# A change to a kernel

A Trainium2 kernel in Tile for eight cores. Each change is traced through the code before it is run; then its result is given, and at the end why.

## The inputs

From the reference program:

~~~python
kernel_name = 'mk_conv_preact_d2_conv_nchw256_cc35da'
~~~

The reference program's inputs, by name, type and shape, before any split over the cores:

~~~text
x: bfloat16 [8, 256, 64, 64]
L0_conv_w_qkv: bfloat16 [768, 256, 1, 1]
L0_conv_w_dw: bfloat16 [768, 1, 5, 5]
L0_conv_w_pw: bfloat16 [768, 8, 1, 1]
L0_conv_w_proj: bfloat16 [256, 512, 1, 1]
L1_conv_qkv_w: bfloat16 [768, 256]
L1_conv_out_w: bfloat16 [256, 256]
L1_conv_proj_lw: bfloat16 [64, 64]
L1_conv_proj_lb: bfloat16 [64]
~~~

## The kernel

This version passes the check below. Parts that the changes do not touch are left out, as marked.

~~~python
from contextlib import ExitStack
import concourse.bass as bass
import concourse.tile as tile
from concourse import mybir
from concourse.masks import make_identity
BF = mybir.dt.bfloat16
F32 = mybir.dt.float32
U32 = mybir.dt.uint32
AF = mybir.ActivationFunctionType
ALU = mybir.AluOpType
AX = mybir.AxisListType
PSUM = bass.MemoryType.PSUM
DRAM = bass.MemoryType.DRAM
class Evac:
    def __init__(self, nc, act_every=2):
        self.nc = nc
        self.load = [0.0, 0.0]
    def pick(self, cols):
        d = self.load[0] + cols / 0.96 + 130
        a = self.load[1] + cols / 1.2 + 200
        if d <= a:
            self.load[0] = d
            return 0
        self.load[1] = a
        return 1
    def add(self, eng, ns):
        self.load[eng] += ns
    def cols(self, ap):
        n = 1
        for s in ap.shape[1:]:
            n *= s
        return n
    def copy(self, out, in_):
        if self.pick(self.cols(in_)) == 0:
            self.nc.vector.tensor_copy(out, in_)
        else:
            self.nc.scalar.activation(out, in_, AF.Copy)
    def relu(self, out, in_):
        if self.pick(self.cols(in_)) == 0:
            self.nc.vector.tensor_scalar_max(out, in_, 0.0)
        else:
            self.nc.scalar.activation(out, in_, AF.Relu)
def bcast(ap, dims):
    return ap
def group_norm(nc, ev, pool, pspool, src, dst, gmat, tag):
    st = pool.tile([128, 2, 8, 6], F32, name=tag + "st")
    mv = pool.tile([128, 2, 2], F32, name=tag + "mv")
    for t in range(2):
        for k in range(8):
            nc.vector.bn_stats(st[:, t, k, :], src[:, t, k * 512:(k + 1) * 512])
        nc.vector.bn_aggr(mv[:, t, :], st[:, t, :, :].rearrange("p a b -> p (a b)"))
    return gn_finish(nc, pool, pspool, mv, gmat, tag)
def gn_finish(nc, pool, pspool, mv, gmat, tag, moments=None):
    s = moments
    if s is None:
        s = pool.tile([128, 2, 2], F32, name=tag + "s")
# ... lines 57 to 59 left out
    gp = pspool.tile([128, 512], F32, name=tag + "gp", tag="mm")
    nc.tensor.matmul(gp[:, 0:4], gmat[:], s[:].rearrange("p a b -> p (a b)"), start=True, stop=True)
    g = pool.tile([128, 2, 2], F32, name=tag + "g")
    nc.vector.tensor_copy(g[:].rearrange("p a b -> p (a b)"), gp[:, 0:4])
    sc = pool.tile([128, 2], F32, name=tag + "sc")
    bi = pool.tile([128, 2], F32, name=tag + "bi")
    var = pool.tile([128, 2], F32, name=tag + "var")
# ... lines 67 to 72 left out
def load_wT(nc, ev, pool, pspool, ident, src_rows, nrow_tiles, ncol_tiles, dst, tag):
    for t in range(nrow_tiles):
        w = pool.tile([128, ncol_tiles * 128], BF, name=tag + "w", tag="wload", bufs=3)
        for po, n, ap in src_rows(t):
            nc.sync.dma_start(out=w[po:po + n, :], in_=ap)
        pt = pspool.tile([128, 4, 128], BF, name=tag + "pt", tag="mm")
        for c in range(ncol_tiles):
            nc.tensor.transpose(pt[:, c, :], w[:, c * 128:(c + 1) * 128], ident[:])
        ev.copy(dst[:, 0:ncol_tiles, t * 128:(t + 1) * 128], pt[:, 0:ncol_tiles, :])
PITCH = 16
ROWS = 68
PH = PITCH * ROWS
QP = 4 * PH
def stage_l0(tc, nc, ev, ins, cst, x, x1, gst):
# ... lines 87 to 89 left out
    with (
        tc.tile_pool(name="l0w", bufs=1) as wp,
        tc.tile_pool(name="l0d", bufs=1, space=DRAM) as dp,
        tc.tile_pool(name="l0o", bufs=1) as op_,
    ):
        wqkvT = wp.tile([128, 2, 768], BF, name="wqkvT")
        wprojT = wp.tile([128, 4, 256], BF, name="wprojT")
        aggq = op_.tile([128, 8, 1024], BF, name="aggq")
        qr = op_.tile([128, 2, QP], BF, name="qr")
        a1 = op_.tile([128, 2, 256], BF, name="a1")
        irep8 = op_.tile([128, 128, 8], BF, name="irep8")
        nc.gpsimd.tensor_copy(irep8[:], ident[:].unsqueeze(2).to_broadcast([128, 128, 8]))
        with (
            tc.tile_pool(name="l0a", bufs=1) as ap_,
            ExitStack() as banks,
        ):
            ps = banks.enter_context(tc.tile_pool(name="l0ps", bufs=6, space=PSUM))
            pkv = banks.enter_context(tc.tile_pool(name="l0kv", bufs=1, space=PSUM))
            dwt = ap_.tile([128, 6, 25], BF, name="dwt")
            pwt = ap_.tile([128, 6, 8], BF, name="pwt")
# ... lines 110 to 115 left out
            wraw = ap_.tile([128, 6, 256], BF, name="wraw", tag="wraw", bufs=1)
# ... lines 117 to 120 left out
            wpraw = ap_.tile([128, 2, 512], BF, name="wpraw")
            nc.sync.dma_start(out=wpraw[:], in_=ins["L0_conv_w_proj"][:, :, 0, 0].rearrange("(t q) c -> q t c", q=128))
            for t in range(6):
                pt = ps.tile([128, 2, 128], BF, name="wpt", tag="mm")
# ... lines 125 to 142 left out
            mom = ap_.tile([128, 2, 2], F32, name="mom1")
            st = ap_.tile([128, 12, 6], F32, name="g1st")
            mv = ap_.tile([128, 2, 2], F32, name="g1mv")
            acc = ap_.tile([128, 2], F32, name="g1acc")
# ... lines 147 to 150 left out
            junk = ap_.tile([128, 2048], BF, name="g1junk", tag="akv", bufs=2)
# ... lines 152 to 161 left out
            xn = ap_.tile([128, 2, 4096], BF, name="xn")
# ... lines 163 to 166 left out
            pwx = ap_.tile([128, 6, 2, 8], BF, name="pwx")
            for hh in range(2):
                nc.vector.tensor_scalar(pwx[:, :, hh, :], pwt[:], cst["parity"][:, hh:hh + 1], None, op0=ALU.mult)
            dwrep = ap_.tile([128, 48, 25], BF, name="dwrep")
            pwrep = ap_.tile([128, 48, 16], BF, name="pwrep")
            irep = ap_.tile([128, 8, 8, 16], BF, name="irep", tag="ln", bufs=1)
            nc.vector.tensor_copy(irep[:], ident[:].rearrange("p (s c) -> p s c", c=16).unsqueeze(2).to_broadcast([128, 8, 8, 16]))
            pwr = ap_.tile([128, 6, 8, 16], BF, name="pwr")
            nc.vector.tensor_copy(pwr[:], pwx[:].rearrange("p t a b -> p t (a b)").unsqueeze(2).to_broadcast([128, 6, 8, 16]))
            for t in range(6):
                pa = ps.tile([128, 512], F32, name="pa", tag="mm")
# ... lines 178 to 185 left out
            dall = ap_.tile([128, 240, 4], BF, name="dall")
            dv = dwrep[:].rearrange("p s (y d) -> p (s y) d", d=5)
            for wm in range(4):
                eng = nc.vector if wm < 3 else nc.gpsimd
                for dx in range(5):
# ... lines 191 to 193 left out
                    elif wm == 3:
                        dtmp = ap_.tile([128, 240], BF, name="dtmp", tag="dtmp", bufs=1)
# ... lines 196 to 200 left out
            qstore = dp.tile([6, 128, QP], BF, name="qstore")
            kv1 = pkv.tile([128, 2, 129], F32, name="kv1")
            kv2 = pkv.tile([128, 2, 129], F32, name="kv2")
            order = [4, 2, 5, 3, 0, 1]
            kvbufs = [ap_.tile([128, 512 + 2], BF, name=f"k1_{i}") for i in range(4)]
# ... lines 206 to 208 left out
            akv = [ap_.tile([128, 8, 4, 257], BF, name=f"akv{i}", tag="akv", bufs=2) for i in range(2)]
            for b in akv:
                nc.gpsimd.memset(b[:, :, :, 256:257], 1.0)
            qpt = [ap_.tile([128, QP], BF, name=f"qp{i}") for i in range(2)]
            def zero_pads(q):
                v = q.rearrange("p (f h b) -> p f h b", f=4, b=PITCH)
                nc.gpsimd.memset(v[:, :, 0:2, :], 0.0)
                nc.gpsimd.memset(v[:, :, 66:68, :], 0.0)
            wins = {}
            cws = {}
            def proj_tile(idx):
# ... lines 220 to 224 left out
                for ch in range(8):
                    pp = ps.tile([128, 512], F32, name="pp", tag="mm")
# ... lines 227 to 230 left out
                win = ap_.tile([128, 8, PH], BF, name="win", tag="win", bufs=2)
                for j in range(8):
                    ph = (j - 2) % 4
                    sh = (j - 2) // 4
                    src = qstore[t].rearrange("(s c) f -> c s f", c=16)
                    eng = nc.sync if j % 2 == 0 else nc.gpsimd
                    eng.dma_start(out=win[j * 16:(j + 1) * 16, :, :], in_=src[:, :, ph * PH + sh: ph * PH + PH + sh])
                wz = win[:].rearrange("p s (h b) -> p s h b", b=PITCH)
# ... lines 239 to 241 left out
                cw = ap_.tile([128, 8, 20, 16], BF, name="cw", tag="cw", bufs=2)
# ... lines 243 to 247 left out
            def conv_kv(idx):
# ... lines 249 to 253 left out
                for m in range(8):
                    pc = ps.tile([128, 512], F32, name="pc", tag="mm")
                    for s in range(8):
# ... lines 257 to 263 left out
                        if s == 3:
                            yield
                    o = dst[:, m, :, (0 if isk else 128):(128 if isk else 256)].rearrange("p w (s o) -> p s w o", s=8)
                    i = pc[:].rearrange("p (s w o) -> p s w o", s=8, w=4)
                    (ev.relu if isk else ev.copy)(o, i)
                    yield
            def CONVW(win, s, r0):
                return win[:, s, r0 * 16:(r0 + 8) * 16]
            def kv2_acc(half):
                b = akv[half]
                for m in range(8):
                    for w in range(4):
                        nc.tensor.matmul(kv2[:, half, :], b[:, m, w, 0:128], b[:, m, w, 128:257],
                                         start=(m == 0 and w == 0 and half == 0), stop=(m == 7 and w == 3), skip_group_check=True)
            def conv_q(t, nh):
                win, cw = wins[t], cws[t]
                wv = win[:].rearrange("p s (h b) -> p s h b", b=PITCH)
                for pr in range(4):
                    pc = ps.tile([128, 512], F32, name="pq", tag="mm")
# ... lines 283 to 293 left out
            def kv1_tiles(lo, hi):
                for t in range(lo, hi):
                    pk = ps.tile([128, 512], F32, name="pk", tag="mm")
                    for c in range(2):
                        nc.tensor.matmul(pk[:], xn[:, c, t * 128:(t + 1) * 128], wqkvT[:, c, 256:768], start=(c == 0), stop=(c == 1))
                    b = kvbufs[t % 4]
                    ev.relu(b[:, 0:256], pk[:, 0:256])
                    ev.copy(b[:, 256:514].rearrange("p (a v) -> p a v", a=2)[:, :, 0:128], pk[:, 256:512].rearrange("p (a v) -> p a v", a=2))
                    for hf in range(2):
                        nc.tensor.matmul(kv1[:, hf, :], b[:, hf * 128:(hf + 1) * 128], b[:, 256 + hf * 129:256 + (hf + 1) * 129],
                                         start=(t == 0 and hf == 0), stop=(t == 31), skip_group_check=True)
            def fold(kv, hf, woff, tag, dst):
                m1 = ap_.tile([128, 128], BF, name=tag + "m", tag="m1", bufs=2)
                nc.vector.tensor_tensor(m1[:], kv[:, hf, 0:128], mask8[:], op=ALU.mult)
                yield
                pt = ps.tile([128, 128], BF, name=tag + "t", tag="mm")
                nc.tensor.transpose(pt[:], m1[:], ident[:])
                m1T = ap_.tile([128, 128], BF, name=tag + "mT", tag="m1T", bufs=2)
                nc.vector.tensor_copy(m1T[:], pt[:])
                yield
                pa = ps.tile([128, 256], F32, name=tag + "a", tag="mm")
                nc.tensor.matmul(pa[:], m1T[:], wprojT[:, woff + hf, :], start=True, stop=True)
                ev.copy(dst, pa[:])
            def scaled(q, pr, direct):
                if direct:
                    nc.vector.tensor_tensor(q, q, pr[:], op=ALU.mult)
                else:
                    rb = ap_.tile([128, 512], BF, name="rb", tag="rb", bufs=2)
                    nc.scalar.activation(rb[:], pr[:], AF.Copy)
                    nc.vector.tensor_tensor(q, q, rb[:], op=ALU.mult)
            def branch1():
                ksc = ap_.tile([128, 2, 32], BF, name="ksc")
# ... lines 326 to 334 left out
                for bk in range(2):
                    rc = ap_.tile([128, 512], BF, name="rc1", tag="rc2", bufs=2)
                    rcs.append(rc)
                    pd = ps.tile([128, 512], F32, name="pd1", tag="mm")
# ... lines 339 to 342 left out
                    ln = ap_.tile([128, 512], F32, name="ln1", tag="ln", bufs=1)
# ... lines 344 to 346 left out
                for j in range(8):
                    for hf in range(2):
                        pr = ps.tile([128, 512], F32, name="pr1", tag="mm")
# ... lines 350 to 355 left out
            def branch2_w():
                a2 = ap_.tile([128, 2, 256], BF, name="a2")
                ks2 = ap_.tile([128, 2], BF, name="ks2")
# ... lines 359 to 361 left out
                irep2 = ap_.tile([128, 4, 2, 4, 16], BF, name="irep2")
                for tt in range(4):
                    nc.gpsimd.tensor_copy(irep2[:, tt, :, :, :], ident[:, tt * 32:(tt + 1) * 32].rearrange("p (s o) -> p s o", s=2).unsqueeze(2).to_broadcast([128, 2, 4, 16]))
                a2r = ap_.tile([128, 8, 256], BF, name="a2r")
                pk = ps.tile([128, 8], F32, name="pk2", tag="mm")
                for t in range(0, 8, 2):
                    pa = ps.tile([128, 2, 256], F32, name="pa2", tag="mm")
# ... lines 369 to 376 left out
                kr = ap_.tile([128, 8], F32, name="kr")
                nc.vector.tensor_copy(kr[:], pk[:])
                yield
                ksc2 = ap_.tile([128, 8, 32], BF, name="ksc2")
# ... lines 381 to 387 left out
            def branch2_q(nh):
                pd = ps.tile([128, 512], F32, name="pd2", tag="mm")
# ... lines 390 to 392 left out
                ln = ap_.tile([128, 512], F32, name="ln2", tag="ln", bufs=1)
                rc = ap_.tile([128, 512], BF, name="rc2", tag="rc2", bufs=2)
# ... lines 395 to 397 left out
                for t in range(8):
                    pr = ps.tile([128, 512], F32, name="pr2", tag="mm")
# ... lines 400 to 404 left out
            def final():
                def xview(t, mt, ph, nh):
                    return t[:, mt, :].rearrange("p (h b f) -> p f h b", f=4, b=16)[:, ph, nh * 32:(nh + 1) * 32, :]
                def rows32(pj, nh, wi, step):
                    for t in range(8):
                        for s2 in range(2):
                            for wp in range(2):
                                mt = s2 ^ step
                                r = slice(s2 * 64 + wp * 32, s2 * 64 + wp * 32 + 32)
                                nc.tensor.matmul(pj[wp][mt][:], a2z[r, wp * 2 + wi, t, mt * 128:(mt + 1) * 128], aggq[r, t, nh * 512:(nh + 1) * 512],
                                                 start=(step == 0 and t == 0), stop=(t == 7), tile_position=(r.start, 0), skip_group_check=True)
                def first(nh, wi):
                    pj = [[ps.tile([128, 512], F32, name=f"pj{mt}", tag="mm") for mt in range(2)] for _ in range(2)]
                    rows32(pj, nh, wi, 0)
                    for wp in range(2):
                        for mt in range(2):
                            p = pj[wp][mt][:].rearrange("p (h b) -> p h b", b=16)
                            nc.vector.tensor_tensor(p, p, xview(x, mt, wp * 2 + wi, nh), op=ALU.add)
                    return pj
                def second_a(nh, wi, pj):
                    for wp in range(2):
                        j = (wp * 2 + wi) * 2 + nh
                        for mt in range(2):
                            for k in range(2):
                                nc.tensor.matmul(pj[wp][mt][:], a1[:, k, mt * 128:(mt + 1) * 128], q1s[:, k, j * 512:(j + 1) * 512], start=False, stop=False, skip_group_check=True)
                def second_b(nh, wi, pj):
                    rows32(pj, nh, wi, 1)
                    for wp in range(2):
                        for mt in range(2):
                            if (nh, wi) != (1, 1):
                                copy(nh, wi, pj, wp, mt)
                def copy(nh, wi, pj, wp, mt):
                    nc.scalar.activation(xview(x1, mt, wp * 2 + wi, nh), pj[wp][mt][:].rearrange("p (h b) -> p h b", b=16), AF.Copy)
                def stats(nh, wi, pj):
                    last = (nh, wi) == (1, 1)
                    pairs = [(0, 0), (0, 1), (1, 0), (1, 1)]
                    def src(wp, mt):
                        return pj[wp][mt][:].rearrange("p (h b) -> p h b", b=16) if last else xview(x1, mt, wp * 2 + wi, nh)
                    for k in range(4):
                        wp, mt = pairs[k]
                        nc.vector.tensor_reduce(gst["xbp"][:, mt, wp * 2 + wi, nh * 32:(nh + 1) * 32], src(wp, mt), axis=AX.X, op=ALU.add)
                        wp, mt = pairs[(k + 2) % 4] if last else pairs[k]
                        j = (wp * 2 + wi) * 2 + nh
                        junk = ap_.tile([128, 32, 16], BF, name="junk", tag="junk", bufs=1)
                        nc.scalar.activation(junk[:], src(wp, mt), AF.Square, accum_out=gst["sq"][:, mt, j:j + 1])
# ... lines 450 to 460 left out
                mom = pool.tile([128, 2, 2], F32, name="mom")
# ... lines 462 to 476 left out
            def run(*gens):
                main, *side = gens
                for _ in main:
                    for g in side:
                        next(g, None)
                for g in side:
                    for _ in g:
                        pass
# ... lines 485 to 488 left out
            w2raw = ap_.tile([128, 6, 256], BF, name="w2raw", tag="wraw", bufs=1)
            nc.scalar.dma_start(out=w2raw[:], in_=ins["L1_conv_qkv_w"][:, :].rearrange("(t q) c -> q t c", q=128))
            for t in range(6):
                pt = ps.tile([128, 2, 128], BF, name="wpt2", tag="mm")
# ... lines 493 to 500 left out
            for t in range(2):
                pt = ps.tile([128, 4, 128], BF, name="wppt", tag="mm")
# ... lines 503 to 505 left out
            q1s = ap_.tile([128, 2, 4096], BF, name="q1s", tag="akv", bufs=2)
            run(conv_kv(3), branch1())
            kv2_acc(1)
            a2z = ap_.tile([128, 4, 8, 256], BF, name="a2z", tag="akv", bufs=2)
            def q0():
                for nh in range(2):
                    yield from conv_q(0, nh)
# ... lines 513 to 517 left out
            ps = banks.enter_context(tc.tile_pool(name="l0ps2", bufs=8, space=PSUM))
            final()
def make_consts(tc, nc, pool):
    c = {}
    ident = pool.tile([128, 128], BF, name="ident")
    make_identity(nc, ident[:])
    c["ident"] = ident
    eps15 = pool.tile([128, 1], F32, name="eps15")
    nc.vector.memset(eps15[:], 1e-15)
    c["eps15"] = eps15
    m8 = pool.tile([128, 128], F32, name="mask8")
# ... lines 529 to 533 left out
    g = pool.tile([128, 128], F32, name="gmat")
    nc.vector.tensor_scalar(g[:], m8[:], 0.125, None, op0=ALU.mult)
    c["gmat"] = g
    par = pool.tile([128, 2], F32, name="parity")
# ... lines 538 to 540 left out
    tp = pool.tile([128, 4, 5], BF, name="toep")
# ... lines 542 to 545 left out
    wm = pool.tile([128, 4], F32, name="wmask")
# ... lines 547 to 554 left out
def stage_l1(tc, nc, ev, ins, cst, x1, emit_out, gst):
    ident, iota64 = cst["ident"], cst["iota64"]
    with tc.tile_pool(name="l1o", bufs=1) as op_:
        kT = op_.tile([128, 2, 64, 64], BF, name="kT")
        ixk = op_.tile([128, 4, 2, 3, 2], U16, name="ixk")
        vsg = op_.tile([128, 2, 64, 64], BF, name="vsg")
        qc = op_.tile([128, 2, 4096], BF, name="qc")
        cq = op_.tile([128, 2, 4096], BF, name="cq")
        kqF = op_.tile([128, 8320], BF, name="kq")
        kq = kqF[:].rearrange("p (a n e) -> p a n e", a=2, e=65)
        ohb = op_.tile([128, 2, 2, 64, 6], BF, name="ohb")
        nc.gpsimd.memset(ohb[:], 0.0)
        wo2T = op_.tile([128, 2, 256], BF, name="wo2T")
        w2lT = op_.tile([128, 4, 256], BF, name="w2lT")
        bout = op_.tile([128, 2], F32, name="bout")
        ones = op_.tile([128, 64], BF, name="ones")
        sbias = op_.tile([128, 1], F32, name="sbias")
        flag = op_.tile([1, 1], I32, name="flag")
        nc.gpsimd.memset(sbias[:], 0.0)
        nc.gpsimd.memset(ones[:], 1.0)
        kg = op_.tile([128, 2, 3, 16, 2, 64], BF, name="kg")
        def mm_chain():
            last = [False]
            def mm(*args, **kw):
                m = nc.tensor.matmul(*args, start=True, stop=True, **kw)
                if last[0]:
                    tc.keep_in_program_order(m)
                last[0] = True
            return mm
        def gather_k(g, i, ordered=False):
            hp, t3 = i // 3, i % 3
            ic = nc.gpsimd.indirect_copy(kg[:, hp, t3, :, :, :].rearrange("p n c k -> p (n c) k").bitcast(F32),
                                    kT[:, hp, :, :].bitcast(F32), ixk[:, g, hp, t3, :], i_know_this_is_slow=True)
            if ordered:
                tc.keep_in_program_order(ic)
        def gather_v(g, vg, i, pg):
            mm = mm_chain()
            h2, e0 = i // 16, i % 16 * 4
            for ee in range(4):
                for tp in range(2):
                    mm(pg[tp * 64:(tp + 1) * 64, ee * 96:(ee + 1) * 96].rearrange("p (a n t) -> p a n t", a=2, n=16), vsg[:, h2, e0 + ee, :],
                       ohb[:, h2, :, g * 16:(g + 1) * 16, tp::2])
            ev.copy(vg[h2][:].rearrange("p a n t e -> p e (a n t)")[:, e0:e0 + 4, :], pg[:, 0:384].rearrange("p (e x) -> p e x", e=4))
        def scores(g, hp, n2, st, start):
            for np_ in range(2):
                n = g * 16 + np_ * 8 + n2
                for t3 in range(3):
                    o = (np_ * 3 + t3) * 64
                    for h2 in range(2):
                        r = slice(h2 * 64, (h2 + 1) * 64)
                        nc.tensor.matmul(st[h2][:, o:o + 64], kg[r, hp, t3, np_ * 8 + n2, :, :].rearrange("p a k -> p (a k)"),
                                         qc[r, hp, n * 64:(n + 1) * 64], start=start, stop=True, skip_group_check=True)
        def scores_T(g, hp, n2, kg, p1):
            for h2 in range(2):
                for np_ in range(2):
                    n = g * 16 + np_ * 8 + n2
                    nc.tensor.matmul(p1[h2][np_ * 64:(np_ + 1) * 64, 0:384].rearrange("p (t k) -> p t k", t=3), qc[h2 * 64:(h2 + 1) * 64, hp, n * 64:(n + 1) * 64],
                                     kg[h2 * 64:(h2 + 1) * 64, hp, :, np_ * 8 + n2, :, :].rearrange("p t c k -> p t (c k)"), start=True, stop=True)
        with (
            tc.tile_pool(name="l1a", bufs=1) as ap_,
            tc.tile_pool(name="l1d", bufs=1, space=DRAM) as dp,
            tc.tile_pool(name="l1ps", bufs=7, space=PSUM) as ps,
        ):
            sc, bi, xb = gst["sc"], gst["bi"], gst["xb"]
            xn = ap_.tile([128, 2, 4096], BF, name="xn2")
            for ch in range(8):
                for t in range(2):
# ... lines 622 to 624 left out
                    elif (ch, t) in ((4, 1), (5, 1)):
                        nc.scalar.activation(xn[:, t, o], x1[:, t, o], AF.Identity, bias=bi[:, t:t + 1], scale=sc[:, t:t + 1])
                    else:
                        nc.vector.tensor_scalar(xn[:, t, o], x1[:, t, o], sc[:, t:t + 1], bi[:, t:t + 1], op0=ALU.mult, op1=ALU.add)
            comp = ap_.tile([128, 2, 2, 64], BF, name="comp")
            nc.gpsimd.memset(comp[:], 0.0)
            kvbF = ap_.tile([128, 8320], BF, name="kvbT")
# ... lines 632 to 636 left out
            w2f = ap_.tile([128, 2, 512], F32, name="w2f", tag="wtmp")
            nc.gpsimd.tensor_copy(w2f[:], w2T[:, :, 0:512])
            def topk():
                pq = ps.tile([128, 4, 64], F32, name="pqb", tag="mm")
# ... lines 641 to 644 left out
                qkb = ap_.tile([128, 4, 64], F32, name="qkb", tag="qkb")
                nc.vector.tensor_copy(qkb[:], pq[:])
                yield
                scr = ap_.tile([64, 2, 2, 64], F32, name="scr")
                for h2 in range(2):
                    pss = ps.tile([128, 512], F32, name="pss", tag="mm")
# ... lines 651 to 654 left out
                mx8 = ap_.tile([64, 4, 8], F32, name="mx8")
                ix8 = ap_.tile([64, 4, 8], U32, name="ix8")
# ... lines 657 to 661 left out
                ixf = ap_.tile([64, 4, 8], F32, name="ixf")
                nc.vector.tensor_copy(ixf[:], ix8[:])
                oh = ap_.tile([64, 2, 6, 2, 64], BF, name="oh")
# ... lines 665 to 668 left out
                rx = ap_.tile([64, 2, 12], BF, name="rx")
                for c in range(2):
                    nc.vector.tensor_copy(rx[:, c, :].rearrange("p (j t) -> p j t", j=4), ixf[:, :, c:6:2])
                pix = ps.tile([128, 8, 12], F32, name="pix", tag="mm")
# ... lines 673 to 682 left out
                pt = ps.tile([128, 2, 6, 64], BF, name="poh", tag="mm")
# ... lines 684 to 691 left out
                cs = ap_.tile([128, 2, 64], F32, name="cs", tag="qkb")
# ... lines 693 to 699 left out
            vd = dp.tile([128, 2, 64, 64], BF, name="vd")
            kacc = ap_.tile([128, 16], F32, name="kacc")
            kvd = dp.tile([128, 2, 64, 65], BF, name="kvd")
            selq = ap_.tile([128, 16, 32], BF, name="selq")
# ... lines 704 to 707 left out
            identf = ap_.tile([128, 128], F32, name="identf")
            nc.gpsimd.tensor_copy(identf[:], ident[:])
            red = ap_.tile([128, 2], F32, name="red")
            nc.gpsimd.memset(red[:], 0.0)
            selk = kg[:].rearrange("p a t n c k -> p (a t n c k)")[0:64, 0:2048].rearrange("p (c g k n d) -> p c g k n d", c=2, g=8, k=8, n=8)
            def selk_part(k):
                if k == 0:
                    nc.gpsimd.memset(selk, 0.0)
                for c in range(2):
                    nc.gpsimd.tensor_copy(selk[:, c, :, k, :, c], ident[0:64, 0:64].rearrange("p (a b) -> p a b", b=8))
            def load_kvb(lo):
                for hp in range(2):
                    kv_dma[0] = nc.sync.dma_start(out=kvbT[hp * 64 + lo:hp * 64 + lo + 16, :, :], in_=kvd[:, hp, lo:lo + 16, :].rearrange("p m e -> m p e"))
                    tc.keep_in_program_order(kv_dma[0])
            kv_dma = [None]
            def tok_gen(mq):
                cks, v1s = {}, {}
                for st in range(16 + 2):
                    tp = st
                    if tp < 16:
                        def proj(name, o):
                            p = ps.tile([128, 8, 64], F32, name=name, tag="mm")
                            for i in range(2):
                                for c in range(2):
                                    t = tp * 2 + i
                                    nc.tensor.matmul(p[:, i * 4:(i + 1) * 4, :].rearrange("p a b -> p (a b)"), xn[:, c, t * 128:(t + 1) * 128], w2T[:, c, o:o + 256], start=(c == 0), stop=(c == 1))
                            return p
                        p1 = proj("p1", 256)
                        ck = ap_.tile([128, 8, 64], BF, name="ck", tag="ck", bufs=4)
                        if mq is None:
                            nc.scalar.activation(ck[:], p1[:], AF.Exp)
                        else:
                            mx = ap_.tile([128, 2, 8], F32, name="mx", tag="mx", bufs=2)
                            nc.vector.tensor_reduce(mx[:, 0, :], p1[:], axis=AX.X, op=ALU.max)
                            ks = ap_.tile([128, 8, 64], F32, name="ks", tag="wtmp")
# ... lines 743 to 748 left out
                        if mq is None:
                            junk = ap_.tile([128, 512], BF, name="junk", tag="junk", bufs=2)
# ... lines 751 to 753 left out
                        z = ap_.tile([128, 2, 8], F32, name="z", tag="z", bufs=3)
                        nc.vector.tensor_reduce(z[:, 0, :], ck[:], axis=AX.X, op=ALU.add)
                        nc.vector.reciprocal(z[:, 1, :], z[:, 0, :])
                        v1 = ap_.tile([128, 8, 65], BF, name="v1", tag="v1", bufs=4)
# ... lines 758 to 762 left out
                    if tp >= 0:
                        pkb = [ps.tile([128, 512], F32, name=f"pkb{b}", tag="mm") for b in range(2)]
# ... lines 765 to 782 left out
            psq = ps.tile([128, 512], F32, name="psq", tag="psq", bufs=1)
            def q_proj(ch, hp):
                pq_ = ps.tile([128, 512], F32, name="pqc", tag="mm")
                for c in range(2):
                    nc.tensor.matmul(pq_[:], w2T[:, c, hp * 128:(hp + 1) * 128], xn[:, c, ch * 512:(ch + 1) * 512], start=(c == 0), stop=(c == 1), skip_group_check=True)
                return pq_
            sqs = []
            def sq_sum(j):
                nc.tensor.matmul(psq[0:32, :], selq[:, j, :], sqs[j][:], start=(j == 0), stop=(j == 15), skip_group_check=True)
            def square(x):
                sq = ap_.tile([128, 512], BF, name="sq", tag="sq", bufs=5)
                tc.keep_in_program_order(nc.gpsimd.tensor_tensor(sq[:], x, x, op=ALU.mult))
                sqs.append(sq)
                if len(sqs) > 3:
                    sq_sum(len(sqs) - 4)
            def v_gen():
                for ch in range(8):
                    for hp in range(2):
                        pv = ps.tile([128, 512], F32, name="pvc", tag="mm")
                        for c in range(2):
                            nc.tensor.matmul(pv[:], w2T[:, c, 512 + hp * 128:512 + (hp + 1) * 128], xn[:, c, ch * 512:(ch + 1) * 512], start=(c == 0), stop=(c == 1))
                        ev.copy(vt[:, hp, ch * 512:(ch + 1) * 512], pv[:])
                        if ch % 2 and hp:
                            ms = slice(ch * 8 - 8, ch * 8 + 8)
                            tc.keep_in_program_order(nc.sync.dma_start(out=vd[:, :, ms, :].rearrange("p a m k -> p a (m k)"), in_=vt[:, :, ms.start * 64:ms.stop * 64]))
# ... lines 808 to 811 left out
            def k_gen():
                for hp in range(2):
                    for ch in range(8):
                        pk = ps.tile([128, 512], F32, name="pkc", tag="mm")
                        for c in range(2):
                            nc.tensor.matmul(pk[:], w2T[:, c, 256 + hp * 128:256 + (hp + 1) * 128], xn[:, c, ch * 512:(ch + 1) * 512], start=(c == 0), stop=(c == 1))
                        kv = kT[:, hp, ch * 8:(ch + 1) * 8, :].rearrange("p m k -> p (m k)")
                        ev.copy(kv, pk[:])
                        yield
# ... lines 821 to 835 left out
            for i in range(36):
                for gen, n, first, last in ((tg, 18, 0, 30), (qg, 17, 6, 36), (kgn, 16, 8, 36), (vg, 16, 4, 30), (tk, 9, 5, 20)):
                    for _ in range((max(min(i + 1, last) - first, 0) * n) // (last - first) - (max(min(i, last) - first, 0) * n) // (last - first)):
                        next(gen, None)
                if i < 8:
# ... lines 841 to 848 left out
            prd = ps.tile([128, 2, 128], F32, name="prd", tag="mm")
            for a in range(2):
                nc.tensor.matmul(prd[0:1, a, :], red[:, a:a + 1], identf[:], start=True, stop=True)
            rmx = ap_.tile([1, 2], F32, name="rmx")
            nc.vector.tensor_reduce(rmx[:], prd[0:1, :, :], axis=AX.X, op=ALU.max)
            unsafe = ap_.tile([1, 1], F32, name="unsafe")
            nc.vector.tensor_tensor(unsafe[:], rmx[:, 0:1], rmx[:, 1:2], op=ALU.mult)
            lim = ap_.tile([1, 2], F32, name="lim")
# ... lines 857 to 862 left out
            def comp_gen():
                for e0 in range(0, 65, 4):
                    ne = min(4, 65 - e0)
                    pcs = ps.tile([128, 4, 2, 64], F32, name="pcs", tag="mm")
                    for e in range(e0, e0 + ne):
                        for h2 in range(2):
                            nc.tensor.matmul(pcs[h2 * 64:(h2 + 1) * 64, e - e0, :, :], kvbT[:, h2 * 64:(h2 + 1) * 64, e], comp[:, h2, :, :], start=True, stop=True)
                    if e0 < 64:
                        ev.copy(kq[:, :, :, e0:e0 + 4].rearrange("p a n e -> p (a n) e"), pcs[:].rearrange("p e a n -> p (a n) e"))
                    else:
                        nc.vector.tensor_scalar(kq[:, :, :, 64], pcs[:, 0, :, :], 1e-6, None, op0=ALU.add)
                    yield
            last_dma = kv_dma[0].ins
            def out_weights():
                woT = ap_.tile([128, 4, 256], BF, name="woT")
                wor = ap_.tile([128, 2, 4, 64], BF, name="wor")
                nc.sync.dma_start(out=wor[:], in_=ins["L1_conv_out_w"][:, :].rearrange("(t q) (h e) -> q t h e", q=128, e=64))
                wod = ap_.tile([128, 2, 4, 2, 64], BF, name="wod")
                for u in range(2):
                    nc.gpsimd.tensor_copy(wod[:, :, :, u, :], wor[:])
                for t in range(2):
                    pt = ps.tile([128, 4, 128], BF, name="wopt", tag="mm")
# ... lines 885 to 887 left out
                    pt2 = ps.tile([128, 2, 128], BF, name="wopt2", tag="mm")
# ... lines 889 to 891 left out
                pl = ap_.tile([64, 2, 64], BF, name="pl")
                for u in range(2):
                    nc.sync.dma_start(out=pl[:, u, :], in_=ins["L1_conv_proj_lw"][:, :])
                lb = ap_.tile([64, 1], BF, name="lb")
                nc.sync.dma_start(out=lb[:], in_=ins["L1_conv_proj_lb"][:].unsqueeze(1))
                for h2 in range(2):
                    pw = ps.tile([128, 512], F32, name="pw2", tag="mm")
                    nc.tensor.matmul(pw[:], pl[:].rearrange("p a b -> p (a b)"), woT[0:64, h2 * 2:h2 * 2 + 2, :].rearrange("p a b -> p (a b)"), start=True, stop=True)
                    nc.scalar.copy(w2lT[:, h2 * 2:h2 * 2 + 2, :], pw[:].rearrange("p (a b) -> p a b", a=2))
                pb = ps.tile([128, 512], F32, name="pb2", tag="mm")
# ... lines 902 to 910 left out
            with tc.If(rv != 0):
                mq = ap_.tile([128, 128], BF, name="mq")
                mqT = ap_.tile([128, 128], BF, name="mqT")
                for _ in tok_gen(mq):
                    pass
                ptm = ps.tile([128, 128], BF, name="ptm", tag="mm")
# ... lines 917 to 928 left out
                osf = ap_.tile([128, 2, 2, 512], BF, name="osf", tag="osf", bufs=1)
                for g in (3, 2, 1, 0):
                    for i in range(6):
                        gather_k(g, i)
                    for i in range(32):
                        gather_v(g, vgf, i, ps.tile([128, 512], F32, name="pvf", tag="mm"))
                    for hp in range(2):
                        mxs = ap_.tile([128, 2, 64], F32, name="mxs", tag="mxs", bufs=1)
                        nc.gpsimd.memset(mxs[:], 0.0)
                        for n2 in range(8):
                            p1 = [ps.tile([128, 512], F32, name=f"p1m{h2}", tag="mm") for h2 in range(2)]
# ... lines 940 to 942 left out
                        mxb = ap_.tile([128, 128], BF, name="mxb", tag="mxb", bufs=1)
                        nc.vector.tensor_scalar(mxb[:], mxs[:].rearrange("p a b -> p (a b)"), -1.0, None, op0=ALU.mult)
                        pm = ps.tile([128, 128], BF, name="pm", tag="mm")
                        nc.tensor.transpose(pm[:], mxb[:], ident[:])
                        nm = ap_.tile([128, 128], BF, name="nm", tag="nm", bufs=1)
                        nc.vector.tensor_copy(nm[:], pm[:])
                        for n2 in range(8):
                            sf = [ps.tile([128, 512], F32, name=f"sf{h2}", tag="mm") for h2 in range(2)]
                            pf = [ap_.tile([128, 6, 64], BF, name=f"pf{h2}", tag="v1", bufs=4) for h2 in range(2)]
# ... lines 952 to 958 left out
                            od = [ps.tile([128, 512], F32, name=f"odf{k}", tag="mm") for k in range(2)]
# ... lines 960 to 965 left out
                            rf = ap_.tile([128, 128], F32, name="rf", tag="rf", bufs=1)
                            nc.vector.reciprocal(rf[:], od[0][:, 0:128])
                            nc.vector.tensor_tensor(osf[:, hp, :, n2 * 64:(n2 + 1) * 64], od[1][:, 0:128].rearrange("p (a q) -> p a q", a=2), rf[:].rearrange("p (a q) -> p a q", a=2), op=ALU.mult)
                    for mt in range(2):
                        for np_ in range(2):
                            fx = ps.tile([128, 512], F32, name="fx", tag="mm")
# ... lines 972 to 974 left out
                            nc.vector.tensor_tensor(xs, xs, fx[:], op=ALU.add)
                for lo in range(0, 64, 16):
                    load_kvb(lo)
                for _ in comp_gen():
                    pass
                nc.gpsimd.memset(qc[:], 0.0)
                nc.gpsimd.memset(sbias[:], -200.0)
        with (
            tc.tile_pool(name="l1m", bufs=1) as mp,
            tc.tile_pool(name="l1mps", bufs=8, space=PSUM) as ps,
        ):
            def T1(name):
                return ps.tile([128, 512], F32, name=name, tag="t")
            vgt, ptt, osb, olb, rbt = {}, {}, {}, {}, {}
            def gv(g, i):
                if i % 16 == 0:
                    vgt.setdefault(g, []).append(mp.tile([128, 2, 16, 3, 64], BF, name="vg", tag="vg", bufs=3))
                gather_v(g, vgt[g], i, T1("pgv"))
            def score(g, hp, n2):
                if n2 == 0:
                    ptt[g, hp] = [mp.tile([128, 6, 8, 64], BF, name=f"pT{h2}", tag="pT", bufs=4) for h2 in range(2)]
                st = [T1(f"st{h2}") for h2 in range(2)]
                scores(g, hp, n2, st, True)
                for h2 in range(2):
                    nc.scalar.activation(ptt[g, hp][h2][:, :, n2, :], st[h2][:, 0:384].rearrange("p (a q) -> p a q", a=6), AF.Exp, scale=0.125)
                    ev.add(1, 380)
            def score_half(g, hp, np_, pair):
                if np_ == 0 and pair == 0:
                    ptt[g, hp] = [mp.tile([128, 6, 8, 64], BF, name=f"pT{h2}", tag="pT", bufs=4) for h2 in range(2)]
                st = [T1(f"st{h2}") for h2 in range(2)]
                for k in range(2):
                    n2 = pair * 2 + k
                    n = g * 16 + np_ * 8 + n2
                    for t3 in range(3):
                        o = (k * 3 + t3) * 64
                        for h2 in range(2):
                            r = slice(h2 * 64, (h2 + 1) * 64)
                            nc.tensor.matmul(st[h2][:, o:o + 64], kg[r, hp, t3, np_ * 8 + n2, :, :].rearrange("p a k -> p (a k)"),
                                             qc[r, hp, n * 64:(n + 1) * 64], start=True, stop=True, skip_group_check=True)
                for h2 in range(2):
                    nc.scalar.activation(ptt[g, hp][h2][:, np_ * 3:(np_ + 1) * 3, pair * 2:pair * 2 + 2, :], st[h2][:, 0:384].rearrange("p (k t q) -> p t k q", k=2, t=3), AF.Exp, scale=0.125)
                    ev.add(1, 380)
            def recip(key, den):
                rb = mp.tile([128, 512], F32, name="rb", tag="rb", bufs=2)
                nc.scalar.activation(rb[:], den[:], AF.Ln)
                nc.scalar.activation(rb[:], rb[:], AF.Exp, scale=-1.0, bias=sbias[:] if key[0] == "s" else 0.0)
                ev.add(1, 980)
                rbt[key] = rb
            ckt = {}
            def weigh(g, hp):
                if hp:
                    ck = gst["w2T"][:].rearrange("p a b -> p (a b)")[:, 0:1024].rearrange("p (n q) -> p n q", q=64)
                else:
                    ck = gst["xbp"][:].rearrange("p a b c -> p (a b c)").bitcast(BF).rearrange("p (n q) -> p n q", q=64)
                nc.gpsimd.tensor_tensor(ck, cq[:, hp, g * 1024:(g + 1) * 1024].rearrange("p (n q) -> p n q", q=64),
                                        kq[:, hp, g * 16:(g + 1) * 16, 64:65].to_broadcast([128, 16, 64]), op=ALU.mult)
                ckt[g, hp] = ck
            def lin_den(g, hp):
                if hp == 0:
                    olb[g] = mp.tile([128, 4, 512], BF, name="olb", tag="olb", bufs=1)
                ck = ckt[g, hp]
                lab = [T1(f"lad{h2}") for h2 in range(2)]
                for np_ in range(2):
                    for h2 in range(2):
                        rr = slice(h2 * 64, (h2 + 1) * 64)
                        r = slice(np_ * 64, (np_ + 1) * 64)
                        nc.tensor.matmul(lab[h2][r, :], ones[rr, :], ck[rr, np_ * 8:(np_ + 1) * 8, :].rearrange("p n q -> p (n q)"), start=True, stop=True)
                for h2 in range(2):
                    recip(("l", g, hp, h2), lab[h2])
            def lin_num(g, hp):
                lab = [T1(f"lab{h2}") for h2 in range(2)]
                for n2 in range(8):
                    for h2 in range(2):
                        rr = slice(h2 * 64, (h2 + 1) * 64)
                        for np_ in range(2):
                            n = g * 16 + np_ * 8 + n2
                            r = slice(np_ * 64, (np_ + 1) * 64)
                            nc.tensor.matmul(lab[h2][r, n2 * 64:(n2 + 1) * 64], kq[rr, hp, n, 0:64], cq[rr, hp, n * 64:(n + 1) * 64], start=True, stop=True)
                for h2 in range(2):
                    nc.vector.tensor_tensor(olb[g][:, hp * 2 + h2, :], lab[h2][:], rbt["l", g, hp, h2][:], op=ALU.mult)
                    ev.add(0, 600)
            def av_den(g, hp, np_):
                oab = T1("oad")
                for t3 in range(3):
                    for h2 in range(2):
                        nc.tensor.matmul(oab[h2 * 64:(h2 + 1) * 64, :], ones[:], ptt[g, hp][h2][:, np_ * 3 + t3, :, :].rearrange("p n q -> p (n q)"), start=(t3 == 0), stop=(t3 == 2))
                recip(("s", g, hp, np_), oab)
            def av_num(g, hp, np_):
                if (hp, np_) == (0, 0):
                    osb[g] = mp.tile([128, 2, 2, 512], BF, name="osb", tag="osb", bufs=1)
                oab = T1("oab")
                for n2 in range(8):
                    for t3 in range(3):
                        for h2 in range(2):
                            nc.tensor.matmul(oab[h2 * 64:(h2 + 1) * 64, n2 * 64:(n2 + 1) * 64], vgt[g][h2][:, hp, np_ * 8 + n2, t3, :],
                                             ptt[g, hp][h2][:, np_ * 3 + t3, n2, :], start=(t3 == 0), stop=(t3 == 2))
                nc.vector.tensor_tensor(osb[g][:, hp, np_, :], oab[:], rbt["s", g, hp, np_][:], op=ALU.mult)
                ev.add(0, 600)
            fts = {}
            def outp_lin(g, mt, nps):
                f = fts[g, mt] = {a: T1(f"f{a}") for a in nps}
                for h in range(4):
                    for np_ in nps:
                        r = slice(np_ * 64, (np_ + 1) * 64)
                        nc.tensor.matmul(f[np_][:], w2lT[r, h, mt * 128:(mt + 1) * 128], olb[g][r, h, :], start=(h == 0), stop=False)
            def outp(g, mt, nps, emit=None, lin=True):
                n0 = g * 16
                if lin:
                    outp_lin(g, mt, nps)
                f = fts[g, mt]
                for np_ in nps:
                    for hp in range(2):
                        nc.tensor.matmul(f[np_][:], wo2T[:, hp, mt * 128:(mt + 1) * 128], osb[g][:, hp, np_, :], start=False, stop=(hp == 1))
                    xs = x1[:, mt, (n0 + np_ * 8) * 64:(n0 + np_ * 8 + 8) * 64]
                    nc.vector.scalar_tensor_tensor(xs, f[np_][:], bout[:, mt:mt + 1], xs, op0=ALU.add, op1=ALU.add)
                    ev.add(0, 660)
                if emit:
                    emit_out(g, emit, x1, mp, {"kg": kg, "kT": kT, "vs": vsg, "qc": qc, "cq": cq})
            ev.load = [0.0, 0.0]
            for hp in range(2):
                weigh(0, hp)
            for g in range(3):
                for i in range(16):
                    score(g, i // 8, i % 8)
                    for k in range(2) if g == 0 else range(1):
                        gv(g, 2 * i + k if g == 0 else 16 + i)
                    if g > 0 and i in (1, 3):
                        outp(g - 1, i // 2, (0, 1), (0, 1) if i == 3 else None)
                    if i in (5, 9):
                        lin_den(g, i // 9)
                    if i in (8, 12):
                        lin_num(g, i // 12)
# ... lines 1107 to 1109 left out
                av = [lambda: av_den(g, 0, 0), lambda: av_den(g, 1, 0), lambda: av_num(g, 0, 0), lambda: av_num(g, 1, 0),
                      lambda: av_den(g, 0, 1), lambda: av_den(g, 1, 1), lambda: av_num(g, 0, 1), lambda: av_num(g, 1, 1)]
                for i, f in enumerate(av):
                    f()
                    for k in range(2):
                        gv(g + 1, 2 * i + k)
                    if i < 2:
                        weigh(g + 1, i)
                    if g == 2 and i == 3:
                        for mt in range(2):
                            outp(2, mt, (0,), (0,) if mt else None)
            g = 3
            for i in range(16):
                score_half(g, i // 4 % 2, i // 8, i % 4)
                if i < 8:
                    for k in range(2):
                        gv(g, 16 + 2 * i + k)
                if i in (0, 2):
                    outp(2, i // 2, (1,), (1,) if i == 2 else None)
                if i in (3, 5):
                    lin_den(g, i // 5)
                if i in (4, 7):
                    lin_num(g, i // 7)
                if i == 8:
                    for hp in range(2):
                        av_den(g, hp, 0)
                if i == 9:
                    for hp in range(2):
                        av_num(g, hp, 0)
                    for mt in range(2):
                        outp_lin(g, mt, (0,))
                if i == 10:
                    for mt in range(2):
                        outp(g, mt, (0,), (0,) if mt else None, lin=False)
            for hp in range(2):
                av_den(g, hp, 1)
            for hp in range(2):
                av_num(g, hp, 1)
            for mt in range(2):
                outp(g, mt, (1,), (1,) if mt else None)
def more_consts(tc, nc, pool, c):
    io = pool.tile([128, 64], F32, name="iota64")
    nc.gpsimd.iota(io[:], pattern=[[1, 64]], base=0, channel_multiplier=0, allow_small_or_imprecise_dtypes=True)
    c["iota64"] = io
def input_shard_spec():
    return {"x": (("core_a", "core_b", "hbm"), None, None, None)}
def kernel(tc, ins, outs):
    nc = tc.nc
    out = outs[0]
    with tc.tile_pool(name="c", bufs=1) as cp, tc.tile_pool(name="od", bufs=1, space=DRAM) as dp:
# ... lines 1160 to 1163 left out
        gst = {"pool": cp, "xb": cp.tile([128, 2, 64], F32, name="xb"), "w2T": cp.tile([128, 2, 768], BF, name="w2T"), "sq": cp.tile([128, 2, 8], F32, name="g2sq"), "xbp": cp.tile([128, 2, 4, 64], F32, name="xbp")}
        x1 = cp.tile([128, 2, 4096], BF, name="x1")
        stage_l0(tc, nc, ev, ins, cst, x1, x1, gst)
        def flat(t, lo, n):
            v = t[:]
            if len(v.shape) == 4:
                v = v.rearrange("p a b c -> p (a b c)")
            elif len(v.shape) == 5:
                v = v.rearrange("p a b c d -> p (a b c d)")
            elif len(v.shape) == 6:
                v = v.rearrange("p a b c d e -> p (a b c d e)")
            else:
                v = v.rearrange("p a b -> p (a b)")
            return v[:, lo:lo + 8 * n].rearrange("p (r f) -> p r f", r=8)
        def emit_out(g, nps, y, mp, dead):
            def halves(t, mt, np_):
                return [(mt, np_, h * 256, 256, flat(t, h * 4096, 256)) for h in range(2)]
            def ed():
                return dp.tile([8, 128, 512], BF, name="ed", tag="ed", bufs=6)[:]
            if g == 0:
                calls = [[(mt, a, 0, 512, ed()) for mt, a in ((0, 0), (0, 1), (1, 0), (1, 1))]]
            elif g == 1:
                calls = [[(0, 0, 0, 512, ed())] + halves(dead["qc"], 0, 1) + halves(dead["cq"], 1, 0) + [(1, 1, 0, 512, ed())]]
            elif g == 2 and nps[0] == 0:
                calls = [halves(dead["qc"], 0, 0) + halves(dead["cq"], 1, 0)]
            elif g == 2:
                calls = [[(mt, 1, 0, 512, flat(dead["kT"], mt * 4096, 512)) for mt in range(2)]]
            elif nps[0] == 0:
                calls = [[(mt, 0, 0, 512, flat(dead["vs"], mt * 4096, 512)) for mt in range(2)]]
            else:
                calls = [[(mt, 1, 0, 512, flat(dead["kg"], mt * 4096, 512)) for mt in range(2)]]
            for pieces in calls:
                with tc.collective(replica_groups=[list(range(8))], shared_outs=[p[4] for p in pieces], sems=len(pieces)) as cc:
                    for c, (mt, a, lo, n, dst) in enumerate(pieces):
                        o = g * 1024 + a * 512 + lo
                        sb = dst.shape[0] == 128
                        cc.remote_dma_broadcast_einops(dst, y[:, mt, o:o + n], remote_sem=cc.sems[c], repeat="R p f -> S p R f" if sb else "R p f -> S R p f")
                    for c, p in enumerate(pieces):
                        cc.wait_inc(cc.sems[c], 16, acquire=[p[4]])
                for mt, a, lo, n, dst in pieces:
                    o = g * 1024 + a * 512 + lo
                    od = out[:, mt * 128:(mt + 1) * 128, :, :].rearrange("r p h w -> p r (h w)" if dst.shape[0] == 128 else "r p h w -> r p (h w)")
                    nc.sync.dma_start(out=od[:, :, o:o + n], in_=dst)
        stage_l1(tc, nc, ev, ins, cst, x1, emit_out, gst)
~~~

## The check

Each version is built for the chip and then run in the instruction-level simulator with its race detector on. The run must end, and the outputs must be finite and agree with the reference within bounds. A version can fail by a data race, a semaphore race, a deadlock, NaN or inf, wrong values, a read of memory that it has not written, or a refusal by the build. The simulator fills memory that was never written with NaN and refuses most reads of bytes that still belong to an earlier tile. Tile gives a tile its slot at its first write; tiles of one tag take their slots in the order in which the code first writes them, while other ready work may be reordered; a deadlock over slots is found when the kernel is built.

## Change 1, to the kernel above

~~~diff
--- before.py
+++ after.py
@@ -1100,24 +1100,27 @@
                         gv(g, 2 * i + k if g == 0 else 16 + i)
                     if g > 0 and i in (1, 3):
                         outp(g - 1, i // 2, (0, 1), (0, 1) if i == 3 else None)
-                    if i in (5, 9):
-                        lin_den(g, i // 9)
-                    if i in (8, 12):
-                        lin_num(g, i // 12)
+                    if i == 4:
+                        lin_den(g, 0)
+                    if i == 7:
+                        lin_num(g, 0)
+                        weigh(g + 1, 0)
+                    if i in (9, 12):
+                        av_den(g, 0, i // 12)
+                    if i in (11, 14):
+                        av_num(g, 0, i // 14)
                     if i in (7, 15):
                         for k in range(3):
                             gather_k(g + 1, i // 8 * 3 + k)
-                av = [lambda: av_den(g, 0, 0), lambda: av_den(g, 1, 0), lambda: av_num(g, 0, 0), lambda: av_num(g, 1, 0),
-                      lambda: av_den(g, 0, 1), lambda: av_den(g, 1, 1), lambda: av_num(g, 0, 1), lambda: av_num(g, 1, 1)]
+                av = [lambda: av_den(g, 1, 0), lambda: av_den(g, 1, 1), lambda: av_num(g, 1, 0), lambda: av_num(g, 1, 1), lambda: lin_den(g, 1), lambda: lin_num(g, 1)]
                 for i, f in enumerate(av):
+                    for k in range(i * 16 // 6, (i + 1) * 16 // 6):
+                        gv(g + 1, k)
                     f()
-                    for k in range(2):
-                        gv(g + 1, 2 * i + k)
-                    if i < 2:
-                        weigh(g + 1, i)
-                    if g == 2 and i == 3:
-                        for mt in range(2):
-                            outp(2, mt, (0,), (0,) if mt else None)
+                weigh(g + 1, 1)
+                if g == 2:
+                    for mt in range(2):
+                        outp(2, mt, (0,), (0,) if mt else None)
             g = 3
             for i in range(16):
                 score_half(g, i // 4 % 2, i // 8, i % 4)
~~~

### Trace

1. The diff has one hunk, all in `stage_l1`'s `for g in range(3)` loop.
 - `lin_den(g, 0)` moves from i=5 to i=4 (tags `olb`, `rb`, PSUM tag `t`).
 - `lin_num(g, 0)` moves from i=8 to i=7, and `weigh(g + 1, 0)` follows it (writes the bytes of `gst["xbp"]`).
 - `av_den(g, 0, 0/1)` now runs at i=9 and 12, and `av_num(g, 0, 0/1)` at i=11 and 14 (read `ptt[g, 0]`, `vgt[g]`; write `osb[g]`).
 - The tail list `av` shrinks from eight entries to six, and now ends with `lin_den(g, 1)` and `lin_num(g, 1)`.
 - `gv(g + 1, k)` is spread over six trips, before `f()`.
 - `weigh(g + 1, 1)` and the g=2 `outp(2, mt, (0,), ...)` come after the list.

2. Linear part, `olb` (bufs=1). `lin_den(g, 0)` at i=4 calls `mp.tile(... tag="olb", bufs=1)`, and the first write is in `lin_num(g, 0)` at i=7. Do readers of `olb[g-1]` remain? For g=1 and 2, `outp(g - 1, ...)` runs at i=1 and i=3, both before i=4. For g=3, `outp(2, ., (1,))` runs at i=0 and 2, and `lin_den` at i=3. The single slot is free each time, so this closes.

3. `weigh(g + 1, 0)` at i=7 overwrites the `xbp` view. Its last reader for g is `lin_den(g, 0)` at i=4, through `ck[rr, np_ * 8:...]`. `lin_num` reads `cq` and `kq`, not `ck`. `ckt[g+1, 0]` is a new key, so `ckt[g, 1]` is untouched. `weigh(g + 1, 1)` overwrites the `w2T` view after `lin_den(g, 1)`, the fifth entry of the list, has read it. Both orders hold.

4. Does the late `lin_num(g, 1)` collide with a broadcast into `cq`? `emit_out` for g=1 runs from `outp(1, 1, ...)` at g=2, i=3. It fills `flat(cq, h*4096, 256)`, columns 0 to 2047 of each half, which are groups 0 and 1. `lin_num(1, 1)` was issued in g=1's tail, and g=2 reads columns 2048 to 3071. The g=2 `outp` comes after the whole list, and its `olb[2]` halves and `osb[2][:, :, 0, :]` are written by then. This closes in program order.

5. `rb` (bufs=2). `lin_den(g, 0)` takes two, read at i=7. `av_den(g, 0, 0)` takes one at i=9, read at i=11; `av_den(g, 0, 1)` takes one at i=12, read at i=14. In the tail, the two `av_den` calls take two, then two `av_num` calls read them, then `lin_den(g, 1)` takes two for `lin_num(g, 1)`. At most two are live, so no slot cycle arises here.

6. `gv(g + 1, k)` ranges: `i * 16 // 6` gives 0, 2, 5, 8, 10, 13, 16. The trips cover 0-1, 2-4, 5-7, 8-9, 10-12 and 13-15: all sixteen, once each. At k=0 a third `vg` tile is taken. For g=0 the slots hold `vgt[0][0]`, `vgt[0][1]`, and the third is `vgt[1][0]`. `gv(1, 16)` comes at g=1, i=0, after the last `av_num(0, 1, 1)`, and takes the slot of `vgt[0][0]`. No cycle.

7. `ptt` for hp=0 at the moved `av_den`. `score(g, 0, n2)` fills columns `n2` 0 to 7 at i=0 to 7, for all six (np_, t3) planes. `av_den(g, 0, 0)` at i=9 reads planes 0 to 2 and `av_den(g, 0, 1)` at i=12 reads planes 3 to 5. All are written by i=7. The probabilities are complete.

8. `vgt` at the moved `av_num`. The read is `vgt[g][h2][:, hp, np_ * 8 + n2, t3, :]` for h2 in 0, 1: all 64 values of the last axis e. The write, in `gather_v`, is `h2, e0 = i // 16, i % 16 * 4` followed by `ev.copy(vg[h2][:].rearrange("p a n t e -> p e (a n t)")[:, e0:e0 + 4, :], ...)`. One call therefore fills only four e columns, though for all hp, n and t. Could hp=0 be complete early? No: the split runs along e, not along hp, so a whole `vg[1]` needs calls 16 to 31.

9. Running g=0: `gv(g, 2 * i + k if g == 0 else 16 + i)`.
 - i=0: calls 0 and 1, `vg[0]` e 0 to 7.
 - i=8: calls 16 and 17; call 16 allocates `vgt[0][1]` and fills e 0 to 3, call 17 e 4 to 7.
 - i=11: calls 22 and 23, e 24 to 31. The same trip then calls `av_num(0, 0, 0)`.
 At that point `vgt[0][1]` holds e 0 to 31. Columns e 32 to 63 wait for calls 24 to 31 at i=12 to 15. The matmul with h2=1 takes all 64 as its stationary operand.

10. Could the scheduler move the later gathers ahead? Tile derives its dependencies from the traced accesses. The copies for calls 24 to 31 come after the read in code order, so they become write-after-read successors of it. They cannot be placed first, and no data dependency can reach back from the read to them.

11. At i=14, `av_num(0, 0, 1)` has calls up to 29, so e 56 to 63 are missing. For g=1 and 2 the calls are `16 + i`: at i=11 up to 27, e 48 to 63 missing; at i=14 up to 30, e 60 to 63 missing. The fault repeats for every g in the loop, and g=3 keeps its own complete sequence (calls 16 to 31 finish at i=7, `av_num` at i=9).

12. What lies in those bytes? `vg` is a tile of `l1m`, opened after `l1a` is closed, and no line clears it. For g=0 the missing columns are either never written or bytes of an earlier pool's tiles. The simulator refuses the latter and has NaN in the former. A later g meets a former `vg` tile's bytes.

13. `osb` (bufs=1), briefly: `osb[g]` is first written at i=11, after `outp(g-1)` at i=3 has read the old one. The order holds. PSUM tag `t` has eight slots; `av_num` holds one and `score` two, each evacuated by the same helper. No fault there.

14. Weighing: the slot questions and the moved `weigh` calls close. The certain fault is `av_num(g, 0, np_)` inside the i loop, reading half of `vgt[0][1]` before `gather_v` has produced it, on every schedule. It is met first at g=0, i=11. A refused read of unwritten or stale bytes is the expected form; NaN in the output is the less likely reading of the same fault.

Verdict before the run: it reads memory that it has not written, or goes out of bounds (chance of passing: 3 in 100).

### Result

The version read memory that it had not written, or went out of bounds.

~~~text
concourse.bass_interp.WorkerFailure: Worker process crashed during simulation: 1 (exit code 1), 2 (exit code 1), 3 (exit code 1), 4 (exit code 1), 5 (exit code 1), 6 (exit code 1), 7 (exit code 1), 8 (exit code 1)
Worker 1 raised RuntimeError: Attempt to read data for sbuf tensor vg_11240 (id: 561) accessed memory that's potentially conflicting with
- v1_4105 (line 757, id: 230)
(The other workers' errors are in this exception's `raised`, and on stderr.)
~~~

## Trying a fix

Steps 8 to 12 found this fault: `vg_11240` is likely the half-gathered `vgt[0][1]`, and `v1_4105` the `v1` tile of the closed pool `l1a`. The repair must place both `av_num(g, 0, np_)` after call 31, while keeping them ahead of the tail's `av_den(g, 1, 0)`.

~~~diff
--- before.py
+++ after.py
@@ -1108,6 +1108,7 @@
                     if i in (9, 12):
                         av_den(g, 0, i // 12)
-                    if i in (11, 14):
-                        av_num(g, 0, i // 14)
+                    if i == 15:
+                        for a in range(2):
+                            av_num(g, 0, a)
                     if i in (7, 15):
                         for k in range(3):
~~~

At i=15 the trip's `gv` has issued call 31 for every g, so both `vg` halves are complete. The two `rb` tiles from i=9 and i=12 are then both live, filling its two slots, but both are read before the tail takes another. `osb` still follows `outp(g - 1, ...)`, and the third `vg` tile follows in the tail. The remaining risk is a fault in the moved `weigh` or later broadcast that the crash hid; the orders traced for them hold. Chance of passing: 88 in 100.

The patched version passed the check.

The pass confirms that both `av_num(g, 0, ...)` calls after call 31 cure the read; the patched version was not run on a chip. It gives up their places at i=11 and 14. Issuing the gathers sooner, as g=3 does, is another repair to try. The try's "must" for both calls is too strict: `rb` has `bufs=2`, so `av_num(g, 0, 0)` alone frees the slot that `av_den(g, 1, 0)` takes.

## Why change 1 failed

A consumer that takes all e values may be issued only when every call that fills a share of them has been issued. The rule comes from the indices in `gather_v` and `av_num`. Before the change, `av_num` for g 0 to 2 ran only after the i loop, when all 32 calls had been issued. A chip would be harmed: by the code, the matmul would multiply leftover bytes as values.

The trace in hindsight. The forecast was right. Steps 8 and 9 decided it: the split along e, and call 23 as the last one by i=11; both hold. The counts in step 11 recompute. The result settles step 12's alternatives: the refused bytes belonged to an earlier pool's tile. The later-g reads of step 11 were not reached as faults. Steps 2 to 6 closed the slots, `rb`, `olb` and the moved `weigh` calls; the patched version keeps those lines and passes, though the reads of `rb` that step 5 puts at i=11 and 14, and step 13's first write of `osb`, now fall at i=15. The verdict rested on printed lines.

To carry over. When a consumer is moved into a loop that still produces its operand, find the axis along which each producer call fills the tile and count the calls issued by the consumer's trip. A split along e leaves every head in a `vg` tile incomplete until the last call that fills that tile.
